# A change to a kernel

A Trainium2 kernel in raw Bass. Each change is traced through the code before it is run; then its result is given, and at the end why.

## The inputs

From the reference program:

~~~python
kernel_name = 'mk_macaron_d1_jaxref_r4_7e7b45'
_drawn_inputs = setup_inputs
def setup_inputs(seed: int=0):
    np.random.seed(seed)
    _w = jnp.asarray
    def _L0_attn_setup():
        import jax, jax.numpy as jnp
        import numpy as np
        DT = 0.01
        DAMP_MIN = 0.0005
        BATCH, SEQ, D_IN, N_STATE = (16, 512, 256, 128)
        key = jax.random.key(seed)
        k1, k2, k3, k4, k5 = jax.random.split(key, 5)
        u = jax.random.normal(k1, (BATCH, SEQ, D_IN), jnp.float32)
        A_real = jnp.minimum(jax.random.normal(k2, (N_STATE,), jnp.float32) * 0.1 - DAMP_MIN, -DAMP_MIN)
        A_imag = jax.random.normal(k3, (N_STATE,), jnp.float32)
        B = jax.random.normal(k4, (N_STATE, D_IN), jnp.float32) * 0.02
        C = jax.random.normal(k5, (D_IN, N_STATE), jnp.float32) * 0.02
        return {'u': u, 'A_real': A_real, 'A_imag': A_imag, 'B': B, 'C': C}
    _L0_attn_in = _L0_attn_setup()
    def _L0_ffn_setup():
        import jax, jax.numpy as jnp
        import numpy as np
        B, S, D, E, F = (2, 512, 256, 8, 1024)
        key = jax.random.key(seed)
        ks = jax.random.split(key, 4)
        return {'hidden_states': jax.random.normal(ks[0], (B, S, D), dtype=jnp.float32), 'Wr': jax.random.normal(ks[1], (D, E), dtype=jnp.float32) * (1.0 / np.sqrt(D)), 'W1': jax.random.normal(ks[2], (E, D, F), dtype=jnp.float32) * (1.0 / np.sqrt(D)), 'b1': jnp.zeros((E, F), dtype=jnp.float32), 'W2': jax.random.normal(ks[3], (E, F, D), dtype=jnp.float32) * (1.0 / np.sqrt(F)), 'b2': jnp.zeros((E, D), dtype=jnp.float32)}
    _L0_ffn_in = _L0_ffn_setup()
    _d = {'L0_attn_u': _L0_attn_in['u'], 'L0_attn_A_real': _L0_attn_in['A_real'], 'L0_attn_A_imag': _L0_attn_in['A_imag'], 'L0_attn_B': _L0_attn_in['B'], 'L0_attn_C': _L0_attn_in['C'], 'L0_ffn_Wr': _L0_ffn_in['Wr'], 'L0_ffn_W1': _L0_ffn_in['W1'], 'L0_ffn_b1': _L0_ffn_in['b1'], 'L0_ffn_W2': _L0_ffn_in['W2'], 'L0_ffn_b2': _L0_ffn_in['b2']}
    _x0 = _d['L0_attn_u']
    _d['L0_attn_u'] = jax.random.normal(jax.random.fold_in(jax.random.key(seed), 1), (1, 4096, 256), dtype=_x0.dtype)
    del _x0
    return _d
def setup_inputs(seed=0):
    import zlib
    import numpy as np
    out = dict(_drawn_inputs(seed))
    spreads = {'L0_ffn_b1': (0.0, 0.279), 'L0_ffn_b2': (0.0, 0.1)}
    factors = {}
    for name, (base, spread) in spreads.items():
        noise = np.random.default_rng([zlib.crc32(name.encode()), seed]).standard_normal(out[name].shape)
        drawn = base * np.exp(spread * noise) if base else spread * noise
        out[name] = jnp.asarray(drawn.astype(out[name].dtype))
    for name, factor in factors.items():
        out[name] = (out[name] * factor).astype(out[name].dtype)
    return out
~~~

## The kernel

This version passes the check below. Parts that the changes do not touch are left out, as marked.

~~~python
import math
from contextlib import ExitStack
import concourse.bass as bass
from concourse import mybir
F32 = mybir.dt.float32
F16 = mybir.dt.float16
BF16 = mybir.dt.bfloat16
I32 = mybir.dt.int32
U32 = mybir.dt.uint32
U8 = mybir.dt.uint8
ALU = mybir.AluOpType
ACT = mybir.ActivationFunctionType
AX = mybir.AxisListType.X
ABSMAX = bass.bass_isa.ReduceOp.absmax
P = 128
T = 4096
D = 256
DC = D // P
E = 8
F = 1024
FC = F // P
N = 128
NJ = T // P
CH = 512
CT = CH // P
NC = T // CH
NT = NJ + E - 1
NTE = NT + NT % 2
PAIRS = 2
RW = D + 2
NB = E + 1
GR = 8
RING = 6
EPS = 1e-5
DT = 0.01
BIG = 8192.0
SX = 2.0 ** 10
TOP = 2.0 ** 14
HB = float(D)
EXPONENT = 0x7F800000
TINY = 1e-30
WE = DC * F
WB = 2 * WE * 2
LAG = 4
NW = 2 * E
class Chain:
    def __init__(self, engine, sem):
        self.engine, self.sem, self.n = engine, sem, 0
    def link(self, instruction):
        instruction.then_inc(self.sem, 1)
        self.n += 1
        self.engine.wait_ge(self.sem, self.n)
def macaron(nc, A):
    u, out = A["L0_attn_u"][0], A["out"][0]
    x1_dram = nc.dram_tensor("x_after_ffn1", [T, RW], F32, kind="Internal").ap()
    rec_dram = {ph: nc.dram_tensor(f"records_{ph}", [T, 4], F32, kind="Internal").ap() for ph in (1, 2)}
    x2_dram = nc.dram_tensor("x_after_ssm", [T, D], F32, kind="Internal").ap()
    ctx = ExitStack()
    with ctx:
        def sb(name, shape, dt=F32):
            return ctx.enter_context(nc.sbuf_tensor(name, shape, dt))
        def sem(name):
            return ctx.enter_context(nc.semaphore(name))
        ARENA = 15872
# ... lines 65 to 67 left out
        part_i = sb("part_i", [P, 1], I32)
        iota_i = sb("iota_i", [P, P], I32)
        ident = sb("ident", [P, P])
        earlier = sb("earlier", [P, P], BF16)
        ones = sb("ones", [P, P], BF16)
        one = sb("one", [P, 1])
        rev = sb("rev", [P, E])
        iota_h = sb("iota_h", [P, P], F16)
# ... lines 76 to 78 left out
        wr = sb("wr", [P, DC, E])
        wrc = sb("wrc", [P, DC, NB])
        bt = sb("bt", [P, DC, N])
        ct = sb("ct", [P, D + NB])
        b1t = sb("b1t", [P, E * FC])
        ev = sb("ev", [P, 24])
# ... lines 85 to 103 left out
        m2 = sb("m2", [P, NJ])
        sorti = sb("sorti", [P, NT, 3], I32)
        eid = sb("eid", [P, NT], I32)
        def view(at, *shape, dt=F32):
            size = 1
            for s in shape:
                size *= s
            words = size // 2 if dt in (F16, BF16) else size
            assert at + words <= ARENA
            a = big[:, 2 * E * WB + 4 * at:2 * E * WB + 4 * (at + words)].bitcast(dt)
            names = "abcd"[:len(shape)]
            if len(shape) == 1:
                return a
            return a.rearrange("p (" + " ".join(names) + ") -> p " + " ".join(names),
                               **{n: s for n, s in zip(names, shape)})
# ... lines 119 to 125 left out
        onesf = view(13120, P)
        dump = view(14848, DC * F, dt=BF16)
        q1 = view(8320, NJ, NTE, dt=F16)
        sval = view(8960, NJ, NTE, dt=F16)
        place_i = view(9600, 2, NJ, dt=I32)
        place_h = view(9664, 2, NJ, PAIRS, dt=F16)
        onerow = view(10240, NJ, P, dt=F16)
        rt = [view(13312 + 256 * k, E * NJ) for k in range(6)]
        hb = [view(k * 1024, FC, P) for k in range(2)]
        b2b = view(2048, E * D)
        hs = [view(4096 + k * 1024, 2, FC, P, dt=F16) for k in range(2)]
        og = [view(6144 + k * RW, RW) for k in range(2)]
        xg = [view(8192 + k * D, D) for k in range(RING)]
        xng = [view(9728 + k * D, D) for k in range(2)]
        xts = [view(10240 + k * 256, 2, DC, P, dt=F16) for k in range(2)]
        xs = view(0, NJ, RW)
        uns = [view(NJ * RW + k * CT * D, CT, D) for k in range(2)]
        uts = [view(NJ * RW + 2 * CT * D + k * DC * CH, DC, CH) for k in range(2)]
        zz = view(NJ * RW + 2 * CT * D + 2 * DC * CH, 2, CH)
        zb = view(NJ * RW + 2 * CT * D + 2 * DC * CH + 2 * CH, 2, CH)
        hr = [view(NJ * RW + 2 * CT * D + 2 * DC * CH + 4 * CH + k * CH, CH) for k in range(2)]
        aa = view(11264, 2, CH)
        spare = sb("spare", [P, 1])
        ln2 = sb("ln2", [P, 1])
        recf = sb("recf", [P, RING, 4])
        stats = sb("stats", [P, 2, 6])
        var1 = sb("var1", [P, NJ])
        rs = sb("rs", [P, NJ])
        nb = sb("nb", [P, NJ])
        sd = sb("sd", [P, NJ])
        lpart = sb("lpart", [P, CT, E])
        junk = sb("junk", [P, D], BF16)
        banks = ctx.enter_context(nc.psum_tensor("banks", [P, 8 * 512], F32))
        bank = [banks[:, 512 * k:512 * (k + 1)] for k in range(8)]
        dumps = [iota_i[:].bitcast(BF16), junk[:], bank[3][:, 0:D], bank[3][:, D:2 * D]]
        ybanks = banks[:, 4 * 512:8 * 512].rearrange("p (i w) -> p i w", i=CT)
        par_in = sem("par_in")
        xload = [sem(f"xload{c}") for c in range(NC)]
        wload = [sem(f"wload{t}") for t in range(NW)]
        iota_done = sem("iota_done")
        const_done = sem("const_done")
        par_t = sem("par_t")
        par_sb = sem("par_sb")
        dve_chain = sem("dve_chain")
        pool_chain = sem("pool_chain")
        rho_in = sem("rho_in")
        rho_out = sem("rho_out")
        ext_t = sem("ext_t")
        a_stats = sem("a_stats")
        a_nb = sem("a_nb")
        a_t = sem("a_t")
        a_xt = sem("a_xt")
        a_lg = sem("a_lg")
        a_ve = sem("a_ve")
        w_sum = sem("w_sum")
        w_sc = sem("w_sc")
        w_hi = sem("w_hi")
        w_lo = sem("w_lo")
# ... lines 184 to 189 left out
        S = {}
        for ph in (1, 2):
# ... lines 192 to 196 left out
        s_load = [sem(f"s_load{k}") for k in range(NC)]
        s_nb, s_un, s_ut, s_uts, s_g, s_mod, s_hr, s_y, s_lg, s_nm, s_x2, s_sq, s_nb2, s_scan, s_neg, s_lx, s_prod, s_state, s_ext = (
            sem(n) for n in ("s_nb s_un s_ut s_uts s_g s_mod s_hr s_y s_lg s_nm s_x2 s_sq s_nb2 s_scan s_neg s_lx s_prod s_state s_ext").split())
        s_stored = [sem(f"s_stored{k}") for k in range(2)]
        W1 = A["L0_ffn_W1"].rearrange("e (c p) f -> e p c f", p=P)
# ... lines 202 to 205 left out
        def in_slot(k):
            return len(range(k, NT, RING))
        def weight_parts(e, which):
            a = big[:, (2 * e + which) * WB:(2 * e + which + 1) * WB].bitcast(F16)
            if which == 0:
                a = a.rearrange("p (h w) -> p h w", h=2)
            else:
                a = a.rearrange("p (f h d) -> p h f d", f=FC, h=2)
            return a[:, 0], a[:, 1]
        def raw(e, which):
            a = big[:, (2 * e + which + LAG) * WB:(2 * e + which + LAG + 1) * WB].bitcast(F32)
            return a if which == 0 else a.rearrange("p (f d) -> p f d", f=FC)
        braw = view(14336, D)
        craw = view(14592, DC, N)
        b1raw = view(14848, P)[0:E * FC]
        araw = sb("araw", [P, 2])
        NPAR = 6
        BATCHES = ((0, 1), (1, 3), (3, 5), (5, NC))
        block = ctx.enter_context(nc.Block())
        @block.sync
        def _(sp):
            def load_x(c):
                sp.dma_start(xall[:, c], u_chunks[c]).then_inc(xload[c], 16)
# ... lines 229 to 237 left out
            for e in range(E):
# ... lines 239 to 243 left out
                for which, W in enumerate((W1, W2)):
                    at = (2 * e + which + LAG) * WB
                    sp.dma_start(big[:, at:at + WB].bitcast(F32).rearrange("p (c f) -> p c f", c=W.shape[2]), W[e]) \
                        .then_inc(wload[2 * e + which], 16)
            def load_b2(ph):
                if ph == 1:
                    sp.wait_ge(S[ph]["sorted_sb"], 1)
                    sp.wait_ge(w_lo, 2 * (E - 2) + 2)
                else:
                    sp.wait_ge(s_stored[0], 16 * (NC // 2))
                    sp.wait_ge(s_sq, NC // 2)
                sp.dma_start(b2b, A["L0_ffn_b2"].rearrange("e d -> (e d)").partition_broadcast(P)) \
                    .then_inc(S[ph]["b2in"], 16)
            def store_records(ph):
                sp.wait_ge(S[ph]["rec_ready"], 1)
                sp.dma_start(rec_dram[ph].rearrange("(p j) k -> p j k", p=P), records[:]).then_inc(S[ph]["rec_stored"], 16)
# ... lines 260 to 263 left out
            for c in range(NC):
                sp.dma_start(xs[:, c * CT:(c + 1) * CT, :], x1_chunks[c]).then_inc(s_load[c], 16)
            for c in range(NC):
                sp.wait_ge(s_x2, c + 1)
                sp.dma_start(x2_chunks[c], xs[:, c * CT:(c + 1) * CT, 0:D]).then_inc(s_stored[2 * c // NC], 16)
                if c == NC - 2:
                    load_b2(2)
# ... lines 271 to 274 left out
        def _(pool):
            chain = Chain(pool, pool_chain)
            pool.iota(iota_i[:], [[1, P]], base=0, channel_multiplier=0).then_inc(iota_done, 1)
            pool.iota(part_i[:], [[0, 1]], base=0, channel_multiplier=1).then_inc(iota_done, 1)
            pool.memset(mhalf[:], -0.5).then_inc(iota_done, 1)
# ... lines 280 to 285 left out
            pool.tensor_tensor(shift, xneg, rstd, ALU.mult).then_inc(a_nb, 1)
            def ffn(ph, src, dst):
                s = S[ph]
                table = src
# ... lines 290 to 293 left out
                def fetch(q):
                    k = q % RING
                    if q >= RING:
                        pool.wait_ge(s["o"], q - RING + 1)
                    for to, source, index in ((xg[k], table, 0), (recf[:, k, :], rec_dram[ph], 1)):
                        if index == 1 and q == 0:
                            pool.wait_ge(s["sorted_all"], 1)
                            pool.wait_ge(s["rec_stored"], 16)
                        pool.indirect_dma_start(to, None, source, bass.IndirectOffsetOnAxis(
                            ap=sorti[:, q, index:index + 1].bitcast(U32), axis=0)).then_inc(s["gath"][k], 16)
                def scatter(q):
                    pool.wait_ge(s["o"], q + 1)
                    pool.indirect_dma_start(dst, bass.IndirectOffsetOnAxis(ap=sorti[:, q, 2:3].bitcast(U32), axis=0),
                                            og[q % 2] if ph == 1 else og[q % 2][:, 0:D], None, bounds_check=T - 1, oob_is_err=False) \
                        .then_inc(s["scat"][q % RING], 16)
# ... lines 309 to 315 left out
            def inverse_deviations(k):
                first, last = BATCHES[k]
                for c in range(first, last):
                    pool.wait_ge(s_load[c], 16)
                of = slice(first * CT, last * CT)
                chain.link(pool.tensor_scalar(var1[:, of], xs[:, of, D + 1], EPS, None, ALU.add))
                chain.link(pool.tensor_tensor(rs[:, of], var1[:, of], mhalf[:, of], ALU.pow))
                pool.wait_ge(s_neg, k + 1)
                pool.tensor_tensor(nb[:, of], nb[:, of], rs[:, of], ALU.mult).then_inc(s_nb, 1)
                pool.tensor_tensor(sd[:, of], rs[:, of], var1[:, of], ALU.mult).then_inc(s_nb, 1)
            def second_norm(of):
                chain.link(pool.tensor_scalar(m2[:, of], m2[:, of], 1.0 / D, EPS, ALU.mult, ALU.add))
                chain.link(pool.tensor_tensor(rstd[:, of], m2[:, of], mhalf[:, of], ALU.pow))
                pool.tensor_tensor(shift[:, of], nmean[:, of], rstd[:, of], ALU.mult).then_inc(s_nb2, 1)
# ... lines 330 to 350 left out
        def _(act):
            def turned_x(c):
                act.wait_ge(a_t, c + 1)
                if c >= 2:
                    act.wait_ge(a_lg, c - 1)
                for d in range(DC):
                    last = act.copy(xt[c % 2][:, d, :], bank[2 * (c % 2) + d][:])
                last.then_inc(a_xt, 1)
            def row_sums(e, which):
                act.wait_ge(wload[2 * e + which], 16)
                src = raw(e, which)
                to = dump if which == 0 else dump.rearrange("p (f d) -> p f d", f=FC)
                n = 2 * e + which
                if n:
                    act.wait_ge(w_sum, n)
                act.activation(to, src, ACT.Abs, accum_out=wsum[:, n:n + 1]).then_inc(w_sum, 1)
            def high_part(e, which):
                hi, lo = weight_parts(e, which)
                n = 2 * e + which
                act.wait_ge(w_sc, e + 1)
                if e >= 2:
                    act.wait_ge(w_lo, n - LAG + 1)
                act.activation(hi, raw(e, which), ACT.Copy, scale=wscale[:, n:n + 1]).then_inc(w_hi, 1)
            def odds(ph):
                act.wait_ge(S[ph]["diff"], 1)
                act.activation(rt[1], rt[0], ACT.Exp, bias=ln2[:, 0:1]).then_inc(S[ph]["exps"], 1)
            turned_x(0)
            turned_x(1)
# ... lines 379 to 402 left out
            def ffn(ph):
                s = S[ph]
                act.activation(spare[:], mhalf[:, 0:1], ACT.Gelu)
                def norm(q):
                    if q >= 2:
                        act.wait_ge(s["turned"], q - 1)
                    act.wait_ge(s["gath"][q % RING], q // RING * 32 + 32)
                    act.activation(xng[q % 2], xg[q % RING], ACT.Identity, bias=recf[:, q % RING, 0:1],
                                   scale=recf[:, q % RING, 1:2]).then_inc(s["xn"], 1)
                experts = {}
                def high_x(q):
                    if q == 0:
                        act.wait_ge(owners, ph)
                        act.wait_ge(inv_done, 1)
                    e = experts[q] = act.value_load(eid[0:1, q:q + 1], min_val=0, max_val=E - 1)
                    act.wait_ge(s["turned"], q + 1)
                    if q >= 2:
                        act.wait_ge(s["xt"], q - 1)
                        act.wait_ge(s["m1"], q * 2 - 2)
                    src = bank[6 + q % 2][:, 0:DC * P].rearrange("p (c t) -> p c t", c=DC)
                    act.activation(xts[q % 2][:, 0], src, ACT.Copy, scale=xscale[:, bass.ds(e, 1)]).then_inc(s["xt_hi"], 1)
                norm(0)
                high_x(0)
                norm(1)
                high_x(1)
                norm(2)
                for q in range(NT):
                    e = experts[q]
                    for half in range(2):
# ... lines 432 to 434 left out
                        for f in range(half * 4, half * 4 + 4):
                            src = bank[2 * (q % 2) + half][:, (f % 4) * P:(f % 4 + 1) * P]
                            last = act.activation(hb[q % 2][:, f, :], src, ACT.Gelu,
                                                  bias=b1t[:, bass.ds(e * FC + f, 1)], scale=inv1[:, bass.ds(e, 1)])
                        last.then_inc(s["gelu"], 1)
                    if q + 2 < NT:
                        high_x(q + 2)
                    if q + 3 < NT:
                        norm(q + 3)
            ffn(1)
            act.activation(spare[:], mhalf[:, 0:1], ACT.Exp)
            def normalise(c):
                act.wait_ge(s_nb, 1 + 2 * sum(first <= c for first, last in BATCHES[1:]))
                if c >= 2:
                    act.wait_ge(s_ut, c - 1)
                for i in range(CT):
                    j = c * CT + i
                    act.activation(uns[c % 2][:, i, :], xs[:, j, 0:D], ACT.Identity, bias=nb[:, j:j + 1],
                                   scale=rs[:, j:j + 1]).then_inc(s_un, 1)
            def turned(c):
                act.wait_ge(s_ut, c + 1)
                if c >= 2:
                    act.wait_ge(s_lx, c - 1)
                for d in range(DC):
                    last = act.copy(uts[c % 2][:, d, :], bank[d])
                last.then_inc(s_uts, 1)
            def squares(c):
                if c + 1 == NC:
                    act.wait_ge(s_y, NC)
                    act.copy(xs[:, c * CT:NJ, 0:D], ybanks[:, :, 0:D]).then_inc(s_x2, 1)
                act.wait_ge(s_x2, c + 1)
                act.wait_ge(s_nm, c + 1)
                if c >= 1:
                    act.wait_ge(s_sq, c)
                for i in range(CT):
                    j = c * CT + i
                    last = act.activation(dumps[i], xs[:, j, 0:D], ACT.Square, bias=nmean[:, j:j + 1],
                                          accum_out=m2[:, j:j + 1])
                last.then_inc(s_sq, 1)
            normalise(0)
            turned(0)
            normalise(1)
            turned(1)
            normalise(2)
            for c in range(NC):
                if c + 2 < NC:
                    turned(c + 2)
                if c + 3 < NC:
                    normalise(c + 3)
                if c >= 1:
                    squares(c - 1)
# ... lines 486 to 489 left out
        def _(dve):
            chain = Chain(dve, dve_chain)
            link = chain.link
            dve.wait_ge(iota_done, 4)
            dve.tensor_copy(iota_r[:], iota_i[:])
            link(dve.tensor_copy(part[:], part_i[:]))
            dve.tensor_scalar(ident[:], iota_r[:], part[:], None, ALU.is_equal).then_inc(const_done, 1)
            dve.tensor_scalar(onesf, iota_r[:], part[:], -1.0, ALU.is_lt, ALU.mult)
            link(dve.tensor_scalar(gbc, iota_r[:], part[:], BIG, ALU.is_equal, ALU.mult))
            link(dve.tensor_tensor(earlier[:], onesf, gbc, ALU.add))
            dve.memset(ones[:], 1.0)
            dve.memset(onesf, 1.0).then_inc(const_done, 1)
            dve.memset(one[:], 1.0)
            dve.memset(ln2[:], math.log(2.0))
            dve.tensor_scalar(rev[:], iota_r[:, 0:E], -1.0, float(E), ALU.mult, ALU.add)
            dve.tensor_copy(iota_h[:], iota_r[:])
            dve.tensor_copy(nmean[:], token_i[:])
            link(dve.memset(records[:, :, 3], 0.0))
            dve.tensor_copy(token_h[:, 0:NJ // 2, :], nmean[:, 0:NJ // 2].unsqueeze(2).to_broadcast([P, NJ // 2, PAIRS]))
            dve.tensor_scalar(token_h[:, NJ // 2:NJ, :],
                              nmean[:, NJ // 2:NJ].unsqueeze(2).to_broadcast([P, NJ // 2, PAIRS]), 1.0, None, ALU.add)
            dve.memset(wrc[:, :, E], 1.0 / D)
            def entry_stats(c):
                dve.wait_ge(xload[c], 16)
                for i in range(CT):
                    last = dve.bn_stats(xstat[:, c * CT + i, :], xall[:, c, i, :])
                last.then_inc(a_stats, 1)
                dve.wait_ge(a_stats, c + 1)
                for i in range(CT):
                    last = dve.bn_aggr(xmv[:, c * CT + i, :], xstat[:, c * CT + i, :])
                return last
            def weight_scales(e):
                two = slice(2 * e, 2 * e + 2)
                dve.wait_ge(w_sum, 2 * e + 2)
                link(dve.tensor_scalar(wsum[:, two], wsum[:, two], TINY, 1.0 / TOP, ALU.max, ALU.mult))
                link(dve.tensor_scalar(wmag[:, two].bitcast(I32), wsum[:, two].bitcast(I32), EXPONENT, None,
                                       ALU.bitwise_and))
                dve.reciprocal(wscale[:, two], wmag[:, two]).then_inc(w_sc, 1)
            def low_part(e, which):
                hi, lo = weight_parts(e, which)
                n = 2 * e + which
                dve.wait_ge(w_hi, n + 1)
                dve.scalar_tensor_tensor(lo, raw(e, which), wscale[:, n:n + 1], hi, ALU.mult, ALU.subtract) \
                    .then_inc(w_lo, 1)
# ... lines 534 to 539 left out
            link(dve.tensor_reduce(bound[:, NW:NW + E], b1t[:].rearrange("p (e c) -> p e c", c=FC), AX, ALU.max,
                                   apply_absolute_value=True))
            dve.tensor_copy(bt[:], bank[4][:, 0:DC * N].rearrange("p (c n) -> p c n", c=DC))
            dve.tensor_copy(ct[:, 0:D], bank[4][:, DC * N:DC * N + D]).then_inc(par_sb, 1)
            entry_stats(1)
            dve.wait_ge(ext_t, 1)
            dve.tensor_copy(ct[:, D:D + NB], bank[7][:, 0:NB])
            entry_stats(2)
            col = lambda k: ev[:, k:k + 1]
# ... lines 549 to 568 left out
            def double(n):
                c0, s0 = turn[:, 0, 0:n], turn[:, 1, 0:n]
                cn, sn = turn[:, 0, n - 1:n], turn[:, 1, n - 1:n]
                dve.tensor_scalar(back[:, 0, 0:n], s0, sn, None, ALU.mult)
                link(dve.tensor_scalar(back[:, 1, 0:n], c0, sn, None, ALU.mult))
                dve.scalar_tensor_tensor(turn[:, 0, n:2 * n], c0, cn, back[:, 0, 0:n], ALU.mult, ALU.subtract)
                link(dve.scalar_tensor_tensor(turn[:, 1, n:2 * n], s0, cn, back[:, 1, 0:n], ALU.mult, ALU.add))
            def readout(part):
                col_a, col_b, how = (0, 1, ALU.subtract) if part == 0 else (1, 0, ALU.add)
                tmp = aa[:, part, :]
                link(dve.tensor_scalar(tmp, turn[:, col_b, :], col(15), None, ALU.mult))
                link(dve.scalar_tensor_tensor(back[:, part, :], turn[:, col_a, :], col(14), tmp, ALU.mult, how))
            def bounds_up():
                dve.wait_ge(g_t, 1)
                link(dve.tensor_reduce(gtop[0:NW + E, :], bank[7][0:NW + E, 0:P], AX, ALU.max))
                dve.tensor_scalar(gbc[0:NW + E, :], onesf[0:NW + E, :], gtop[0:NW + E, :], None, ALU.mult) \
                    .then_inc(g_max, 1)
# ... lines 586 to 598 left out
            je = lambda a: a.rearrange("p (j e) -> p j e", e=E)
            ej = lambda a: a.rearrange("p (e j) -> p e j", e=E)
            swap = lambda a: a.rearrange("p (e j) -> p j e", e=E)
            over_e = lambda a: a.unsqueeze(2).to_broadcast([P, NJ, E])
            top = rt[5][:, 0:NJ]
            first = rt[5][:, NJ:2 * NJ]
            pos = rt[5][:, 2 * NJ:3 * NJ]
            tile = rt[5][:, 3 * NJ:4 * NJ]
            small = lambda k: rt[5][:, 5 * NJ + 8 * k:5 * NJ + 8 * k + 8]
            cnt, tiles, tend, base = small(0), small(1), small(2), small(3)
            onehot = rt[3][:, 0:E * NJ // 2].bitcast(BF16)
            def route_choose(ph):
                s = S[ph]
                link(dve.tensor_reduce(top, logits[:], AX, ALU.max))
                link(dve.tensor_tensor(je(rt[2]), logits[:], over_e(top), ALU.is_equal))
                link(dve.tensor_tensor(je(rt[2]), je(rt[2]), rev[:].unsqueeze(1).to_broadcast([P, NJ, E]), ALU.mult))
                link(dve.tensor_reduce(first, je(rt[2]), AX, ALU.max))
                dve.tensor_tensor(je(onehot), rev[:].unsqueeze(1).to_broadcast([P, NJ, E]), over_e(first),
                                  ALU.is_equal).then_inc(s["onehot"], 1)
                dve.tensor_tensor(je(rt[0]), logits[:], over_e(top), ALU.subtract).then_inc(s["top"], 1)
            def route_odds(ph):
                s = S[ph]
                dve.wait_ge(s["top"], 1)
                dve.wait_ge(a_nb if ph == 1 else s_nb2, ph)
                dve.tensor_tensor(je(rt[0]), je(rt[0]), over_e(rstd), ALU.mult).then_inc(s["diff"], 1)
            def route_count(ph):
                s = S[ph]
                dve.wait_ge(s["counts"], 1)
                total, before = (ej(bank[0][:, 256 * k:256 * k + 256]) for k in (1, 0))
                link(dve.tensor_reduce(cnt, total, AX, ALU.add))
                link(dve.tensor_scalar(tiles.bitcast(I32), cnt, float(P - 1), None, ALU.add))
                link(dve.tensor_scalar(tend.bitcast(I32), tiles.bitcast(I32), 7, None, ALU.arith_shift_right))
                link(dve.scalar_tensor_tensor(base, tend.bitcast(I32), float(P), cnt, ALU.mult, ALU.subtract))
                link(dve.tensor_tensor(total[:, 1:E, 0], total[:, 1:E, 0], base[:, 0:E - 1], ALU.add))
                link(dve.tensor_tensor_scan(rt[4], one[:].to_broadcast([P, E * NJ]), bank[0][:, 256:512], -1.0,
                                            ALU.mult, ALU.add))
                link(dve.tensor_tensor(rt[2], rt[4], bank[0][:, 0:256], ALU.add))
                with nc.allow_low_precision(reason="whole numbers under 2 ** 24, exact as int32"):
                    link(dve.tensor_reduce(tile.bitcast(I32), swap(rt[2]), AX, ALU.max))
            def route_tiles(ph):
                posi = tile.bitcast(I32)
                dve.tensor_scalar(place_i[:, 0], posi, P - 1, None, ALU.bitwise_and)
                link(dve.tensor_scalar(place_i[:, 1], posi, 7, None, ALU.arith_shift_right))
                link(dve.tensor_copy(place_h, place_i.unsqueeze(3).to_broadcast([P, 2, NJ, PAIRS])))
                pairs = lambda a: a.rearrange("p j (k t) -> p j k t", t=PAIRS)
                link(dve.tensor_tensor(
                    pairs(q1), iota_h[:, int(BIG) // P:int(BIG) // P + NTE].rearrange("p (k t) -> p k t", t=PAIRS).unsqueeze(1)
                    .to_broadcast([P, NJ, NTE // PAIRS, PAIRS]),
                    place_h[:, 1].unsqueeze(2).to_broadcast([P, NJ, NTE // PAIRS, PAIRS]), ALU.is_equal))
                dve.tensor_tensor(pairs(sval), pairs(q1),
                                  token_h[:].unsqueeze(2).to_broadcast([P, NJ, NTE // PAIRS, PAIRS]), ALU.mult) \
                    .then_inc(S[ph]["vals"], 1)
            def route_rows(ph, g):
                of = slice(GR * g, GR * g + GR)
                dve.tensor_tensor(
                    onerow[:, of, :].rearrange("p j (k t) -> p j k t", t=PAIRS),
                    iota_h[:].rearrange("p (k t) -> p k t", t=PAIRS).unsqueeze(1).to_broadcast([P, GR, P // PAIRS, PAIRS]),
                    place_h[:, 0, of, :].unsqueeze(2).to_broadcast([P, GR, P // PAIRS, PAIRS]), ALU.is_equal) \
                    .then_inc(S[ph]["row"], 1)
            def route_owners(ph):
                ntc = view(12288, NT, E)
                link(dve.tensor_copy(tiles, tend.bitcast(I32)))
                link(dve.tensor_tensor_scan(tend, one[:].to_broadcast([P, E]), tiles, 0.0, ALU.mult, ALU.add))
                link(dve.tensor_tensor(ntc, iota_r[:, 0:NT].unsqueeze(2).to_broadcast([P, NT, E]),
                                       tend.unsqueeze(1).to_broadcast([P, NT, E]), ALU.is_ge))
                eidf = view(12800, NT)
                link(dve.tensor_reduce(eidf, ntc, AX, ALU.add))
                dve.tensor_scalar(eid[:], eidf, float(E - 1), None, ALU.min).then_inc(owners, 1)
            def route_weigh(ph):
                s = S[ph]
                dve.wait_ge(s["exps"], 1)
                link(dve.tensor_reduce(halfp, je(rt[1]), AX, ALU.add))
                dve.reciprocal(halfp, halfp).then_inc(s["rec_ready"], 1)
            def route_sorted(ph):
                s = S[ph]
                dve.wait_ge(s["rowused"], NJ // GR)
                number = bank[1][:, 0:NT]
                upper, empty, token, high = (view(12928 + NTE * k, NT) for k in range(4))
                dve.tensor_scalar(empty, number, 0.0, BIG, ALU.is_equal, ALU.mult)
                link(dve.tensor_scalar(upper, number, 0.0, None, ALU.is_gt))
                link(dve.tensor_tensor(token, number, upper, ALU.subtract))
                link(dve.scalar_tensor_tensor(token, token, float(T // 2), empty, ALU.add, ALU.add))
                dve.tensor_scalar(sorti[:, :, 0], token, float(T - 1), None, ALU.min).then_inc(s["sorted_sb"], 1)
                dve.wait_ge(s["sorted_sb"], 1)
                dve.tensor_scalar(sorti[:, :, 1], sorti[:, :, 0], P - 1, 5, ALU.bitwise_and, ALU.arith_shift_left)
                dve.tensor_copy(sorti[:, :, 2], token)
                link(dve.tensor_scalar(high.bitcast(I32), sorti[:, :, 0], 7, None, ALU.arith_shift_right))
                dve.tensor_tensor(sorti[:, :, 1], sorti[:, :, 1], high.bitcast(I32), ALU.add).then_inc(s["sorted_all"], 1)
            def ffn(ph):
                s = S[ph]
                dve.wait_ge(owners, ph)
                experts = {}
                def split_x(q):
                    e = experts[q] = dve.value_load(eid[0:1, q:q + 1], min_val=0, max_val=E - 1)
                    src = bank[6 + q % 2][:, 0:DC * P].rearrange("p (c t) -> p c t", c=DC)
                    sc = xscale[:, bass.ds(e, 1)]
                    dve.wait_ge(s["xt_hi"], q + 1)
                    dve.scalar_tensor_tensor(xts[q % 2][:, 1], src, sc, xts[q % 2][:, 0], ALU.mult, ALU.subtract) \
                        .then_inc(s["xt"], 1)
                def split_h(q):
                    sc = hscale[:, bass.ds(experts[q], 1)]
                    if q >= 2:
                        dve.wait_ge(s["m2"], q - 1)
                    for half in range(2):
                        f = slice(4 * half, 4 * half + 4)
                        dve.wait_ge(s["gelu"], q * 2 + half + 1)
                        dve.tensor_scalar(hs[q % 2][:, 0, f, :], hb[q % 2][:, f, :], sc, None, ALU.mult) \
                            .then_inc(s["h_hi"], 1)
                        dve.wait_ge(s["h_hi"], q * 2 + half + 1)
                        dve.scalar_tensor_tensor(hs[q % 2][:, 1, f, :], hb[q % 2][:, f, :], sc,
                                                 hs[q % 2][:, 0, f, :], ALU.mult, ALU.subtract).then_inc(s["hsplit"], 1)
# ... lines 710 to 729 left out
                split_h(0)
                for q in range(NT):
                    if q + 2 < NT:
                        split_x(q + 2)
                    if q + 1 < NT:
                        split_h(q + 1)
                    result(q)
# ... lines 737 to 791 left out
            def logits_of(c):
# ... lines 793 to 796 left out
                else:
                    dve.wait_ge(s_ext, 1)
                    ext, from_x = (bank[2][:, 64 * k:64 * k + 4 * w].rearrange("p (i e) -> p i e", e=w)
                                   for k, w in ((0, NB), (1, E)))
                    scores, mean = ext[:, :, 0:E], ext[:, :, E]
                dve.scalar_tensor_tensor(nmean[:, of], mean, -1.0, xs[:, of, D], ALU.mult, ALU.subtract).then_inc(s_nm, 1)
                dve.wait_ge(s_nb, 2 * sum(first <= c for first, last in BATCHES))
                link(dve.tensor_tensor(lpart[:], from_x, sd[:, of].unsqueeze(2).to_broadcast([P, CT, E]), ALU.mult))
                dve.tensor_tensor(logits[:, of, :], lpart[:], scores, ALU.add).then_inc(s_lg, 1)
            def add_y(c):
                dve.wait_ge(s_y, c + 1)
                rows = xs[:, c * CT:(c + 1) * CT, 0:D]
                dve.tensor_tensor(rows, rows, ybanks[:, :, 0:D], ALU.add).then_inc(s_x2, 1)
            def negative_means(k):
                begin, end = BATCHES[k]
                for c in range(begin, end):
                    dve.wait_ge(s_load[c], 16)
                of = slice(begin * CT, end * CT)
                dve.tensor_scalar(nb[:, of], xs[:, of, D], -1.0, None, ALU.mult).then_inc(s_neg, 1)
            for k in range(len(BATCHES) - 1):
                negative_means(k)
            for c in range(NC):
# ... lines 819 to 823 left out
                for part_of in range(2):
                    scan = dve.tensor_tensor_scan(zz[:, part_of, :], rho[:].to_broadcast([P, CH]), zz[:, part_of, :],
                                                  state[:, part_of:part_of + 1], ALU.mult, ALU.add)
                scan.then_inc(s_scan, 1)
                if c >= 1:
                    logits_of(c - 1)
                    add_y(c - 1)
                else:
                    negative_means(len(BATCHES) - 1)
                dve.wait_ge(s_scan, c + 1)
                link(dve.tensor_tensor(zb, zz, back[:], ALU.mult))
                if c >= 2:
                    dve.wait_ge(s_y, c - 1)
                dve.tensor_tensor(hr[c % 2], zb[:, 0, :], zb[:, 1, :], ALU.add).then_inc(s_hr, 1)
            logits_of(NC - 1)
            dve.wait_ge(s_lg, NC)
            route_choose(2)
            route_count(2)
# ... lines 842 to 850 left out
        def _(pe):
            pe.wait_ge(const_done, 2)
            pe.wait_ge(par_in, 16 * NPAR)
            for c in range(DC):
                pe.transpose(bank[4][:, c * N:(c + 1) * N], braw[:, c * P:(c + 1) * P], ident[:])
                pe.transpose(bank[4][:, DC * N + c * P:DC * N + (c + 1) * P], craw[:, c, :], ident[:])
            pe.transpose(bank[5][:, 0:E * FC], b1raw, ident[0:E * FC, 0:E * FC])
            for c in range(DC):
                last = pe.matmul(bank[5][:, E * FC:E * FC + E], onesf, wr[:, c, :], start=(c == 0), stop=(c == DC - 1))
            last.then_inc(par_t, 1)
            def turn_rows(src, to, done):
                for d in range(DC):
                    for i in range(CT):
                        last = pe.transpose(to[d][:, i * P:(i + 1) * P], src[:, i, d * P:(d + 1) * P], ident[:])
                last.then_inc(done, 1)
            def idle(times, to, width=P):
                for _ in range(times):
                    pe.matmul(to[:, 0:width], ident[:], iota_r[:] if width == P else turn[:, 0, 0:width], start=True, stop=True)
            def entry_turn(c):
                pe.wait_ge(xload[c], 16)
                if c >= 2:
                    pe.wait_ge(a_xt, c - 1)
                turn_rows(xall[:, c], bank[2 * (c % 2):2 * (c % 2) + 2], a_t)
            entry_turn(0)
            for c in range(NC):
                if c + 1 < NC:
                    entry_turn(c + 1)
                if c == 0:
                    pe.wait_ge(par_sb, DC)
                    for d in range(DC):
                        last = pe.matmul(bank[7][:, 0:NB], craw[:, d, :], wrc[:, d, :], start=(d == 0), stop=(d == DC - 1))
                    last.then_inc(ext_t, 1)
                pe.wait_ge(a_xt, c + 1)
                for i in range(CT):
                    at = (c * CT + i) * E
                    for d in range(DC):
                        last = pe.matmul(bank[6][:, at:at + E], xt[c % 2][:, d, i * P:(i + 1) * P], wrc[:, d, 0:E],
                                         start=(d == 0), stop=(d == DC - 1))
                last.then_inc(a_lg, 1)
            def largest_bounds():
                pe.wait_ge(g_in, 1)
                pe.transpose(bank[7][0:NW + E, 0:P], bound[:], ident[:]).then_inc(g_t, 1)
                pe.wait_ge(g_max, 1)
                pe.matmul(bank[7][:, 256:256 + NW + E], gbc[0:NW + E, :], ident[0:NW + E, 0:NW + E], start=True,
                          stop=True).then_inc(g_all, 1)
            def route(ph):
                s = S[ph]
                onehot = rt[3][:, 0:E * NJ // 2].bitcast(BF16)
                pe.wait_ge(s["onehot"], 1)
                if ph == 1:
                    pe.wait_ge(par_sb, 1 + DC)
                by_expert = onehot.rearrange("p (j e) -> p e j", e=E)
                counted = [bank[0][:, 256 * k:256 * k + 256].rearrange("p (e j) -> p e j", e=E) for k in range(2)]
                pe.matmul(counted[0], earlier[:], by_expert, start=True, stop=True)
                pe.matmul(counted[1], ones[:], by_expert, start=True, stop=True).then_inc(s["counts"], 1)
                if ph == 2:
                    idle(18, bank[2])
                pe.wait_ge(s["vals"], 1)
                for g in range(NJ // GR):
                    pe.wait_ge(s["row"], g + 1)
                    for j in range(GR * g, GR * g + GR):
                        last = pe.matmul(bank[1][:, 0:NTE], onerow[:, j, :], sval[:, j, :], start=(j == 0), stop=(j == NJ - 1))
                    last.then_inc(s["rowused"], 1)
                if ph == 2:
                    idle(12, bank[2])
            def ffn(ph):
                s = S[ph]
                def turn_tile(q):
                    pe.wait_ge(s["xn"], q + 1)
                    if q >= 2:
                        pe.wait_ge(s["xt"], q - 1)
                    for d in range(DC):
                        last = pe.transpose(bank[6 + q % 2][:, d * P:(d + 1) * P], xng[q % 2][:, d * P:(d + 1) * P],
                                            ident[:])
                    last.then_inc(s["turned"], 1)
                def weights_of(q):
                    return pe.snap(pe.value_load(eid[0:1, q:q + 1], min_val=0, max_val=E - 1) * (2 * WB))
                def product1(q, w):
                    pe.wait_ge(s["xt"], q + 1)
                    for half in range(2):
                        acc = bank[2 * (q % 2) + half]
                        if q >= 2:
                            pe.wait_ge(s["gelu"], q * 2 - 3 + half)
                        blocks = [[big[:, bass.ds(w + 2 * (wpart * WE + d * F + f * P), 2 * P)].bitcast(F16)
                                   for wpart in range(2) for d in range(DC)] for f in range(4 * half, 4 * half + 4)]
                        for block_of in blocks[0] + blocks[1] + blocks[2] + blocks[3]:
                            pe.lower_ap(block_of, for_matmul_weights=True)
                        for f, weights in enumerate(blocks):
                            n = 0
# ... lines 940 to 946 left out
                def product2(q, w):
# ... lines 948 to 950 left out
                    for half in range(2):
# ... lines 952 to 956 left out
                        for f, (high, low) in zip(fs, parts):
                            pe.matmul(acc, hs[q % 2][:, 0, f, :], high, start=(f == 0), stop=False)
                            pe.matmul(acc, hs[q % 2][:, 0, f, :], low, start=False, stop=False)
                            last = pe.matmul(acc, hs[q % 2][:, 1, f, :], high, start=False, stop=(f == FC - 1))
                    last.then_inc(s["m2"], 1)
                turn_tile(0)
                idle(8 if ph == 1 else 5, bank[3])
                pe.wait_ge(owners, ph)
                w = weights_of(0)
# ... lines 966 to 968 left out
                turn_tile(1)
                for q in range(NT):
                    if q + 1 < NT:
                        w_next = weights_of(q + 1)
                    if q + 2 < NT:
                        turn_tile(q + 2)
                    if q + 1 < NT:
                        product1(q + 1, w_next)
                    product2(q, w)
# ... lines 978 to 981 left out
            def turn_chunk(c):
                if c >= 1:
                    pe.wait_ge(s_uts, c)
                for i in range(CT):
                    pe.wait_ge(s_un, c * CT + i + 1)
                    for d in range(DC):
                        last = pe.transpose(bank[d][:, i * P:(i + 1) * P], uns[c % 2][:, i, d * P:(d + 1) * P], ident[:])
                    if c == 0 and i + 1 < CT:
                        idle(1, bank[2])
                last.then_inc(s_ut, 1)
                if c == 0:
                    idle(4, bank[2])
            def into_states(c):
                pe.wait_ge(s_uts, c + 1)
                if c >= 1:
                    pe.wait_ge(s_mod, c)
                for d in range(DC):
                    last = pe.matmul(bank[2], bt[:, d, :], uts[c % 2][:, d, :], start=(d == 0), stop=(d == DC - 1))
                last.then_inc(s_g, 1)
            def out_of_states(c):
                last_one = c + 1 == NC
                if last_one:
                    pe.wait_ge(s_mod, NC)
                else:
                    if c >= 1:
                        pe.wait_ge(s_lg, c)
                        pe.wait_ge(s_x2, c)
                for i in range(CT):
                    to = bank[2][:, 64 + i * E:64 + (i + 1) * E] if last_one else ybanks[:, i, D + NB:D + NB + E]
                    for d in range(DC):
                        last = pe.matmul(to, uts[c % 2][:, d, i * P:(i + 1) * P], wrc[:, d, 0:E],
                                         start=(d == 0), stop=(d == DC - 1))
                last.then_inc(s_lx, 1)
                if last_one:
                    pe.wait_ge(s_lg, c)
                    pe.wait_ge(s_x2, c)
                    for i in range(CT):
                        pe.matmul(ybanks[:, i, 0:D], ident[:], xs[:, c * CT + i, 0:D], start=True, stop=False)
                pe.wait_ge(s_hr, c + 1)
                if last_one:
                    for i in range(CT):
                        last = pe.matmul(bank[2][:, i * NB:(i + 1) * NB], hr[c % 2][:, i * P:(i + 1) * P], ct[:, D:D + NB],
                                         start=True, stop=True)
                    last.then_inc(s_ext, 1)
                width = D if last_one else D + NB
                for i in range(CT):
                    last = pe.matmul(ybanks[:, i, 0:width], hr[c % 2][:, i * P:(i + 1) * P], ct[:, 0:width],
                                     start=not last_one, stop=True)
                last.then_inc(s_y, 1)
            idle(12, bank[2], CH)
            turn_chunk(0)
            into_states(0)
            turn_chunk(1)
            for c in range(NC):
                if c + 1 < NC:
                    into_states(c + 1)
                if c + 2 < NC:
                    turn_chunk(c + 2)
                out_of_states(c)
            route(2)
            ffn(2)
INPUTS = ("L0_attn_u L0_attn_A_real L0_attn_A_imag L0_attn_B L0_attn_C L0_ffn_Wr L0_ffn_W1 L0_ffn_b1 L0_ffn_W2 "
          "L0_ffn_b2").split()
def kernel(**inputs):
    import concourse.bacc as bacc
    import numpy as np
    from concourse.bass_utils import run_bass_kernel_spmd
    nc = bacc.Bacc("TRN2", target_bir_lowering=False, num_devices=1)
    arrays = {name: np.ascontiguousarray(inputs[name]) for name in INPUTS}
    aps = {name: nc.dram_tensor(name, a.shape, F32, kind="ExternalInput").ap() for name, a in arrays.items()}
    aps["out"] = nc.dram_tensor("out", (1, T, D), F32, kind="ExternalOutput").ap()
    macaron(nc, aps)
    return run_bass_kernel_spmd(nc, [arrays], core_ids=[0]).results[0]["out"]
~~~

## The check

Each version is built for the chip and then run in the instruction-level simulator with its race detector on. The run must end, and the outputs must be finite and agree with the reference within bounds. A version can fail by a data race, a semaphore race, a deadlock, NaN or inf, wrong values, a read of memory that it has not written, or a refusal by the build. The simulator fills memory that was never written with NaN and refuses most reads of bytes that still belong to an earlier tile.

## Change 1, to the kernel above

~~~diff
--- before.py
+++ after.py
@@ -157,8 +157,9 @@
         junk = sb("junk", [P, D], BF16)
         banks = ctx.enter_context(nc.psum_tensor("banks", [P, 8 * 512], F32))
         bank = [banks[:, 512 * k:512 * (k + 1)] for k in range(8)]
-        dumps = [iota_i[:].bitcast(BF16), junk[:], bank[3][:, 0:D], bank[3][:, D:2 * D]]
+        dumps = [iota_i[:].bitcast(BF16), junk[:], view(15424, D, dt=BF16), view(15424 + D // 2, D, dt=BF16)]
         ybanks = banks[:, 4 * 512:8 * 512].rearrange("p (i w) -> p i w", i=CT)
+        ylast = [bank[k][:, 0:D] for k in (0, 1, 3, 4)]
         par_in = sem("par_in")
         xload = [sem(f"xload{c}") for c in range(NC)]
         wload = [sem(f"wload{t}") for t in range(NW)]
@@ -461,7 +462,11 @@
             def squares(c):
                 if c + 1 == NC:
                     act.wait_ge(s_y, NC)
-                    act.copy(xs[:, c * CT:NJ, 0:D], ybanks[:, :, 0:D]).then_inc(s_x2, 1)
+                    for pair in (0, 3):
+                        src = banks[:, 512 * pair:512 * (pair + 2)].rearrange("p (i w) -> p i w", i=2)[:, :, 0:D]
+                        at = c * CT + pair - pair // 3
+                        last = act.copy(xs[:, at:at + 2, 0:D], src)
+                    last.then_inc(s_x2, 1)
                 act.wait_ge(s_x2, c + 1)
                 act.wait_ge(s_nm, c + 1)
                 if c >= 1:
@@ -624,15 +629,16 @@
             def route_count(ph):
                 s = S[ph]
                 dve.wait_ge(s["counts"], 1)
-                total, before = (ej(bank[0][:, 256 * k:256 * k + 256]) for k in (1, 0))
+                counted = bank[5 * ph - 5]
+                total, before = (ej(counted[:, 256 * k:256 * k + 256]) for k in (1, 0))
                 link(dve.tensor_reduce(cnt, total, AX, ALU.add))
                 link(dve.tensor_scalar(tiles.bitcast(I32), cnt, float(P - 1), None, ALU.add))
                 link(dve.tensor_scalar(tend.bitcast(I32), tiles.bitcast(I32), 7, None, ALU.arith_shift_right))
                 link(dve.scalar_tensor_tensor(base, tend.bitcast(I32), float(P), cnt, ALU.mult, ALU.subtract))
                 link(dve.tensor_tensor(total[:, 1:E, 0], total[:, 1:E, 0], base[:, 0:E - 1], ALU.add))
-                link(dve.tensor_tensor_scan(rt[4], one[:].to_broadcast([P, E * NJ]), bank[0][:, 256:512], -1.0,
+                link(dve.tensor_tensor_scan(rt[4], one[:].to_broadcast([P, E * NJ]), counted[:, 256:512], -1.0,
                                             ALU.mult, ALU.add))
-                link(dve.tensor_tensor(rt[2], rt[4], bank[0][:, 0:256], ALU.add))
+                link(dve.tensor_tensor(rt[2], rt[4], counted[:, 0:256], ALU.add))
                 with nc.allow_low_precision(reason="whole numbers under 2 ** 24, exact as int32"):
                     link(dve.tensor_reduce(tile.bitcast(I32), swap(rt[2]), AX, ALU.max))
             def route_tiles(ph):
@@ -672,7 +678,7 @@
             def route_sorted(ph):
                 s = S[ph]
                 dve.wait_ge(s["rowused"], NJ // GR)
-                number = bank[1][:, 0:NT]
+                number = bank[6 * ph - 5][:, 0:NT]
                 upper, empty, token, high = (view(12928 + NTE * k, NT) for k in range(4))
                 dve.tensor_scalar(empty, number, 0.0, BIG, ALU.is_equal, ALU.mult)
                 link(dve.tensor_scalar(upper, number, 0.0, None, ALU.is_gt))
@@ -900,7 +906,7 @@
                 if ph == 1:
                     pe.wait_ge(par_sb, 1 + DC)
                 by_expert = onehot.rearrange("p (j e) -> p e j", e=E)
-                counted = [bank[0][:, 256 * k:256 * k + 256].rearrange("p (e j) -> p e j", e=E) for k in range(2)]
+                counted = [bank[5 * ph - 5][:, 256 * k:256 * k + 256].rearrange("p (e j) -> p e j", e=E) for k in range(2)]
                 pe.matmul(counted[0], earlier[:], by_expert, start=True, stop=True)
                 pe.matmul(counted[1], ones[:], by_expert, start=True, stop=True).then_inc(s["counts"], 1)
                 if ph == 2:
@@ -909,7 +915,7 @@
                 for g in range(NJ // GR):
                     pe.wait_ge(s["row"], g + 1)
                     for j in range(GR * g, GR * g + GR):
-                        last = pe.matmul(bank[1][:, 0:NTE], onerow[:, j, :], sval[:, j, :], start=(j == 0), stop=(j == NJ - 1))
+                        last = pe.matmul(bank[6 * ph - 5][:, 0:NTE], onerow[:, j, :], sval[:, j, :], start=(j == 0), stop=(j == NJ - 1))
                     last.then_inc(s["rowused"], 1)
                 if ph == 2:
                     idle(12, bank[2])
@@ -1013,20 +1019,24 @@
                                          start=(d == 0), stop=(d == DC - 1))
                 last.then_inc(s_lx, 1)
                 if last_one:
-                    pe.wait_ge(s_lg, c)
-                    pe.wait_ge(s_x2, c)
-                    for i in range(CT):
-                        pe.matmul(ybanks[:, i, 0:D], ident[:], xs[:, c * CT + i, 0:D], start=True, stop=False)
+                    for i in range(CT - 1):
+                        pe.matmul(ylast[i], ident[:], xs[:, c * CT + i, 0:D], start=True, stop=False)
                 pe.wait_ge(s_hr, c + 1)
                 if last_one:
                     for i in range(CT):
                         last = pe.matmul(bank[2][:, i * NB:(i + 1) * NB], hr[c % 2][:, i * P:(i + 1) * P], ct[:, D:D + NB],
                                          start=True, stop=True)
                     last.then_inc(s_ext, 1)
-                width = D if last_one else D + NB
+                if last_one:
+                    pe.wait_ge(s_lg, c)
+                    pe.wait_ge(s_x2, c)
+                    pe.matmul(ylast[CT - 1], ident[:], xs[:, NJ - 1, 0:D], start=True, stop=False)
                 for i in range(CT):
-                    last = pe.matmul(ybanks[:, i, 0:width], hr[c % 2][:, i * P:(i + 1) * P], ct[:, 0:width],
-                                     start=not last_one, stop=True)
+                    of_states = hr[c % 2][:, i * P:(i + 1) * P]
+                    if last_one:
+                        last = pe.matmul(ylast[i], of_states, ct[:, 0:D], start=False, stop=True)
+                    else:
+                        last = pe.matmul(ybanks[:, i, 0:D + NB], of_states, ct[:], start=True, stop=True)
                 last.then_inc(s_y, 1)
             idle(12, bank[2], CH)
             turn_chunk(0)
~~~

### Trace

1. Hunks in order.
- `dumps`: entries 2 and 3 move from bank 3 to `view(15424, D, BF16)` and `view(15552, D, BF16)`. The new `ylast` names banks 0, 1, 3, 4, columns 0:256.
- ACT `squares`: the single copy out of `ybanks` becomes two copies, from banks 0-1 and banks 3-4, with one `s_x2` increment.
- DVE `route_count`: bank 0 becomes `bank[5*ph-5]`.
- DVE `route_sorted`: bank 1 becomes `bank[6*ph-5]`.
- PE `route`: the same two bank changes.
- PE `out_of_states(7)`: identity matmuls 0-2 run without the waits on `s_lg` and `s_x2`. Those waits move behind the `s_ext` matmuls and before identity matmul 3. The outputs go to `ylast`.

2. Do the new dump bytes overlap anything live? `xs` takes 32*258 = 8256 words. `uns` ends at 10304, `uts` at 12352, `zz` at 13376, `zb` at 14400 and `hr` at 14400+1024 = 15424. The dumps take 15424-15552 and 15552-15680, under ARENA 15872, so the assert holds. 256 BF16 elements match the 256 columns of the input. Of the printed views only `dump` (14848-15872) covers them. ACT wrote it in `row_sums`, and `high_part` on ACT waits for `w_sc`, which DVE raises after `w_sum >= 2*e+2`. The last `row_sums` write is thus finished well before the SSM. Phase 2 `rt` ends at 14848. Some views are left out (lines 119 to 125). A 1024-word table such as `turn` or `back`, if live during the SSM, could not start at 15424, and if it started lower it would already collide with `hr`.

3. Are dump writes ordered between chunks? The four squares of one chunk use four separate dumps, and the next chunk has `act.wait_ge(s_sq, c)`. Entries 2 and 3 do not overlap each other. Nothing reads them. Closed.

4. Does PE overwrite banks 0 and 1 too early? PE order near the end is `into_states(6)`, `turn_chunk(7)`, out(5), `into_states(7)`, out(6), out(7). `turn_chunk(7)` writes banks 0 and 1. ACT `turned(7)` copies both, and its last copy raises `s_uts` to 8. `into_states(7)` waits `s_uts >= 8` before out(7). ACT is strict FIFO per the Trainium skill's PSUM page, so both copies are behind that count. No later transpose targets these banks before `ffn(2)`. Closed.

5. Bank 3: ACT no longer writes it in `squares`, so `squares(6)`, which may run beside out(7), touches only SBUF. The SSM part of PE otherwise writes banks 0, 1, 2 and 4-7. The last phase 1 Gelu read of bank 3 precedes, in ACT order, `normalise` and the `s_un` counts on which `turn_chunk` waits. It is therefore free.

6. Bank 4 is `ybanks` i=0, still holding chunk 6. `ylast[3]` is first written after `pe.wait_ge(s_lg, c)` and `pe.wait_ge(s_x2, c)` with c=7. On DVE, `logits_of(6)` brings `s_lg` to 7 and `add_y(6)` brings `s_x2` to 7, after reading banks 4-7. The eighth `s_x2` increment comes from ACT only after `s_y >= 8`, so it cannot fill in for the seventh.

7. Reads of `xs` rows 28, 29, 30 by the early identity matmuls: who guarantees the load? PE waited `s_un` up to 32 in `turn_chunk(7)`. `normalise(7)` on ACT waits `s_nb`, which Pool raises for batch (5, 8) after `s_load[5..7] >= 16`. The chunk is in SBUF. Writes to these rows come only from the ACT copy after `s_y >= 8`, behind all PE reads. Row 31 has the same cover.

8. The `s_ext` matmuls now precede the two waits. They write bank 2 columns 0:36. The last DVE read of the chunk's driven input from bank 2 is covered by `pe.wait_ge(s_mod, NC)`. Hidden lines of `logits_of` come before the printed else branch; that branch waits `s_ext` before bank 2 is read for chunk 7. For c=6 the readers use `ybanks`, as the matmul to `D+NB:D+NB+E` shows. The value `s_hr >= 8` is raised after DVE's `add_y(6)` in program order anyway.

9. Is there a cycle? DVE at c=7 waits for `s_y >= 7` from out(6), already issued, then raises `s_lg` 7 and `s_x2` 7, then `s_hr` 8. PE waits `s_hr` 8, raises `s_ext`, meets both waits with values 7 and 7, and raises `s_y` 8. DVE `logits_of(7)` needs `s_ext` 1. ACT `squares(7)` needs `s_y` 8, its own `s_x2` 8 and `s_nm` 8. Every producer comes before its waiter needs it.

10. Accumulation bits: the Trainium skill's PSUM page says a first matmul clears the bits of the whole bank. Each `ylast[i]` has its own bank. Between `start=True` (identity) and `start=False` (states), the intervening starts hit bank 2 and the other `ylast` banks only. All four groups therefore sum x + y. For earlier chunks `ct[:]` has D+NB = 265 columns, matching `ybanks[:, i, 0:D + NB]`, with start true as before.

11. ACT copies: pair 0 takes `banks[:, 0:1024]`, banks 0 and 1, to rows 28-29. Pair 3 takes 1536:2560, banks 3 and 4; `at` = 28+3-1 = 30, rows 30-31. `ylast` index 0,1,2,3 matches rows 28..31. Shapes are [P, 2, 256] on both sides. One increment on the second copy brings `s_x2` to 8; strict FIFO covers the first copy. A multi-bank read is legal per the advanced-details page of the Trainium skill.

12. Routing banks: ph=1 gives 0 and 1, unchanged. ph=2 gives 5 and 7, the same on PE and DVE. Their previous contents, chunk 6's y, were read before `s_x2` 7, on which PE waited. ACT's late copy reads 0, 1, 3, 4, so `route(2)`, which starts after `onehot`, meets no bank conflict even if the copy is slow; this would have been a conflict with bank 0 or 1. `idle(18, bank[2])` follows `onehot`, which DVE raises after the wait on `s_lg` NC, so bank 2 is read. `bank[7]` accumulates over 32 matmuls, with idles only in bank 2.

13. Phase 2 FFN reuse. `turn_tile(0)` writes bank 6 and waits `xn` 1. `idle(5, bank[3])` and `product1(0)` on banks 0 and 1 come later. `xn` 1 is raised by ACT after its own wait for `s_x2` 8, so the ylast copies are finished. `turn_tile(1)` writes bank 7, where `number` was read. DVE's linked reads precede `sorted_all`, Pool's fetch waits for it, then gather, `norm(1)` and `xn` 2 follow. Bank 5, a candidate target of `product2` (partly left out), was last touched by linked `route_count` operations. PE waits `row` and `owners` after those.

14. The riskiest new access is the PE write of bank 4 while chunk 6's y was there; `pe.wait_ge(s_x2, c)` directly before it closes it. The next is banks 0 and 1 against `turned(7)`, closed by `pe.wait_ge(s_uts, c + 1)` in `into_states(7)`. Names, shapes, counts and bits agree. What remains uncertain is the left-out views and FFN lines. The forecast is a pass.

Verdict before the run: it passes the check (chance of passing: 88 in 100).

### Result

The version passed the check. It also gave the right result on a Trainium2 chip.

## Why change 1 passed

A near version failed with a data race:

~~~text
PsumBankConflict: PSUM bank conflict (core 0): Activation READ(banks) and the earlier PE WRITE(banks) both use PSUM bank 4, partitions 0-31, and nothing orders them: the earlier instruction is PE instruction #3272 and engine Activation is only synchronized with PE instructions through #3270.
Prior Instruction I-19504 :  PE Matmult out=[dt.float32@banks_set+2304:[[4096, 128], [1, 256]]] in=[dt.bfloat16@weights_arena_set+93696:[[97280, 128], [1, 8], [8, 32]], dt.bfloat16@ones_set:[[128, 128], [1, 128]]] start_tensor_calc=True stop_tensor_calc=True tile_size=(128, 128) tile_position=(0, 0)  update:S[counts_2]++1
[cut]
~~~

From that version to this one:

~~~diff
--- before.py
+++ after.py
@@ -630,5 +630,5 @@
                 s = S[ph]
                 dve.wait_ge(s["counts"], 1)
-                counted = bank[4 * ph - 4]
+                counted = bank[5 * ph - 5]
                 total, before = (ej(counted[:, 256 * k:256 * k + 256]) for k in (1, 0))
                 link(dve.tensor_reduce(cnt, total, AX, ALU.add))
@@ -679,5 +679,5 @@
                 s = S[ph]
                 dve.wait_ge(s["rowused"], NJ // GR)
-                number = bank[4 * ph - 3][:, 0:NT]
+                number = bank[6 * ph - 5][:, 0:NT]
                 upper, empty, token, high = (view(12928 + NTE * k, NT) for k in range(4))
                 dve.tensor_scalar(empty, number, 0.0, BIG, ALU.is_equal, ALU.mult)
@@ -907,5 +907,5 @@
                     pe.wait_ge(par_sb, 1 + DC)
                 by_expert = onehot.rearrange("p (j e) -> p e j", e=E)
-                counted = [bank[4 * ph - 4][:, 256 * k:256 * k + 256].rearrange("p (e j) -> p e j", e=E) for k in range(2)]
+                counted = [bank[5 * ph - 5][:, 256 * k:256 * k + 256].rearrange("p (e j) -> p e j", e=E) for k in range(2)]
                 pe.matmul(counted[0], earlier[:], by_expert, start=True, stop=True)
                 pe.matmul(counted[1], ones[:], by_expert, start=True, stop=True).then_inc(s["counts"], 1)
@@ -916,5 +916,5 @@
                     pe.wait_ge(s["row"], g + 1)
                     for j in range(GR * g, GR * g + GR):
-                        last = pe.matmul(bank[4 * ph - 3][:, 0:NTE], onerow[:, j, :], sval[:, j, :], start=(j == 0), stop=(j == NJ - 1))
+                        last = pe.matmul(bank[6 * ph - 5][:, 0:NTE], onerow[:, j, :], sval[:, j, :], start=(j == 0), stop=(j == NJ - 1))
                     last.then_inc(s["rowused"], 1)
                 if ph == 2:
~~~

The easiest place to break is `route(2)` running beside ACT's late copy of chunk 7. That copy waits for `s_y` at NC and reads banks 0, 1, 3 and 4. PE goes on from `s_y` to the counting matmuls after only `pe.wait_ge(s["onehot"], 1)`. DVE raises `onehot` after `dve.wait_ge(s_lg, NC)`, which does not wait for the eighth `s_x2`. So nothing orders the copy with the counting. `counted = bank[5 * ph - 5]`, on both PE and DVE, keeps them apart: in phase 2 it is bank 5, which the copy does not read.

The near version used `bank[4 * ph - 4]`, bank 4. Its message names the write at `banks_set+2304`, which is 4*512+256, the second `counted` block, with the update of `counts_2`. The part of the message shown does not print the ACT read, but of the ACT reads printed after `route(2)` becomes possible only the second copy, `banks[:, 1536:2560]`, touches bank 4: `ffn(2)` on ACT reads banks 0 to 3, 6 and 7. The deciding rule comes from the message: a PE write and an ACT read in one bank need an order. The PSUM page of the Trainium skill states the same collision per bank and quadrant.

The kernel before the change counted in bank 0 while ACT copied from `ybanks`, banks 4 to 7, so those were disjoint too.

The trace in hindsight. The forecast was right. Step 12 decided it: it sets the counting in bank 5 against ACT's reads of 0, 1, 3, 4, with no order needed. It names banks 0 and 1 as the danger; the near version shows bank 4 is one as well. Step 14 ranks another bank 4 access, the `ylast[3]` write over chunk 6's y, as riskiest; `pe.wait_ge(s_x2, c)` does close that one. Steps 2, 8 and 13 rest partly on left-out lines: the hidden views, the driven-input reads of bank 2, and the places of `squares(7)`, of the owners' routing and of `product2`'s banks. The pass settles those doubts for the simulator, and the chip run gave the right result.

To carry over. When a change moves which PSUM banks a late copy reads, list those banks against every bank that the matrix engine writes next without waiting for the copy. Count whole banks, not columns.
